# A change to a kernel

A Trainium2 kernel in Tile for eight cores. Each change is traced through the code before it is run; then its result is given, and at the end why.

## The inputs

From the reference program:

~~~python
kernel_name = 'mk_seq_postln_d1_jaxref_r8_2afdf5'
~~~

The reference program's inputs, by name, type and shape, before any split over the cores:

~~~text
L0_attn_mu: bfloat16 [4, 1024, 128]
L0_attn_Wq: bfloat16 [128, 128]
L0_attn_bq: bfloat16 [128]
L0_attn_Wk: bfloat16 [128, 128]
L0_attn_bk: bfloat16 [128]
L0_attn_Wv: bfloat16 [128, 128]
L0_attn_bv: bfloat16 [128]
L0_attn_Wm1: bfloat16 [256, 128]
L0_attn_bm1: bfloat16 [128]
L0_attn_Wm2: bfloat16 [128, 128]
L0_attn_bm2: bfloat16 [128]
L0_attn_Wo: bfloat16 [256, 128]
L0_attn_bo: bfloat16 [128]
L0_ffn_norm_scale: bfloat16 [128]
L0_ffn_w_router: bfloat16 [8, 128]
L0_ffn_w_up: bfloat16 [8, 512, 128]
L0_ffn_w_down: bfloat16 [8, 128, 256]
~~~

## The kernel

This version passes the check below.

~~~python
import numpy as np
import concourse.bass as bass
import concourse.tile as tile
from concourse import mybir
F32 = mybir.dt.float32
BF = mybir.dt.bfloat16
ALU = mybir.AluOpType
AF = mybir.ActivationFunctionType
SCALE = 1.0 / float(np.sqrt(128.0))
NEG = -1.0e30
EIGHT = ("core_a", "core_b", "hbm")
GROUP = [list(range(8))]
def input_shard_spec():
    return {
        "L0_attn_mu": (("core_a", "core_b"), None, None),
        "L0_ffn_w_up": (EIGHT, None, None),
        "L0_ffn_w_down": (EIGHT, None, None),
    }
def kernel(tc, ins, outs):
    nc = tc.nc
    out = outs[0]
    pid = nc.tensor.partition_id()
    h = nc.tensor.snap(pid % 2)
    mu = ins["L0_attn_mu"]
    A = lambda n: ins["L0_attn_" + n]
    Fi = lambda n: ins["L0_ffn_" + n]
    with (
        tc.sbuf_pool(name="const", bufs=1) as cp,
        tc.sbuf_pool(name="work", bufs=2) as wp,
        tc.sbuf_pool(name="work4", bufs=4) as wp4,
        tc.psum_pool(name="ps2", bufs=2) as ps2,
        tc.psum_pool(name="ps1", bufs=4) as ps1,
        tc.manual_schedule(),
    ):
        sp, pe, act, dve, pool = nc.sync, nc.tensor, nc.scalar, nc.vector, nc.gpsimd
        ct = lambda name, shape, dt=BF: cp.tile(shape, dt, name=name)
        mm = lambda name, shape, dt=F32: ps1.tile(shape, dt, name=name, tag="mm")
        def off(w):
            a = {0: 2, 1: 515, 2: 1, 3: 514, 4: 0}[w]
            return a + h * 514 if w % 2 == 0 else a - h * 513
        offs = [pe.snap(off(w)) for w in range(5)]
        offs_hi = [pe.snap(off(w) + 256) for w in range(5)]
        off_hi = offs_hi[0]
        moff = pe.snap(1 - h)
        mu_sb = ct("mu_sb", [128, 4, 2, 128])
        wq, wk, wv, wm2 = (ct(n, [128, 128]) for n in ("wq", "wk", "wv", "wm2"))
        wm1, wo = ct("wm1", [128, 2, 128]), ct("wo", [128, 2, 128])
        wup, wdn = ct("wup", [128, 2, 2, 128]), ct("wdn", [128, 256])
        wr, bo_row = ct("wr", [8, 128]), ct("bo_row", [1, 128])
        col = {n: ct("col_" + n, [128, 1]) for n in ("bq", "bm1", "bm2", "bv", "ns")}
        as_col = lambda v: v[:].rearrange("(p o) -> p o", o=1)
        mu_v = mu[0].rearrange("(B p r) d -> p B r d", p=128, r=2)
        sp.dma_start(out=mu_sb[:, 2:4], in_=mu_v[:, 2:4])
        sp.dma_start(out=wq[:], in_=A("Wq")[:, :])
        sp.dma_start(out=wk[:], in_=A("Wk")[:, :])
        sp.dma_start(out=mu_sb[:, 0:2], in_=mu_v[:, 0:2])
        sp.dma_start(out=wup[:], in_=Fi("w_up")[0].rearrange("(g p c) d -> p g c d", g=2, c=2))
        sp.dma_start(out=wdn[:], in_=Fi("w_down")[0])
        sp.dma_start(out=wv[:], in_=A("Wv")[:, :])
        sp.dma_start(out=wm2[:], in_=A("Wm2")[:, :])
        sp.dma_start(out=wo[:], in_=A("Wo").rearrange("(t p) d -> p t d", p=128))
        sp.dma_start(out=wm1[:], in_=A("Wm1").rearrange("(t p) d -> p t d", p=128))
        sp.dma_start(out=wr[:], in_=Fi("w_router")[:, :])
        sp.dma_start(out=bo_row[:], in_=A("bo")[:].rearrange("(o d) -> o d", o=1))
        junk = ct("junk", [128, 640])
        dve.memset(junk[:], 0.0)
        act.preload_act_table_set("exp_and_others")
        ident = ct("ident", [128, 128])
        pool.memset(ident[:], 0.0)
        pool.affine_select(out=ident[:], in_=ident[:], compare_op=ALU.not_equal, fill=1.0,
                           base=0, pattern=[[-1, 128]], channel_multiplier=1)
        X = ct("X", [128, 2 * 514])
        Xv = X[:].rearrange("d (r c) -> d r c", r=2)
        pool.memset(Xv[:, :, 0:2], 0.0)
        pool.dma_start(out=col["bq"][:], in_=as_col(A("bq")))
        pool.dma_start(out=col["ns"][:], in_=as_col(Fi("norm_scale")))
        f_ns = ct("f_ns", [128, 1], F32)
        mask = ct("mask", [128, 129])
        pool.memset(mask[:], 0.0)
        pool.affine_select(out=mask[:], in_=mask[:], compare_op=ALU.is_ge, fill=NEG,
                           base=0, pattern=[[-1, 129]], channel_multiplier=1)
        pool.tensor_copy(f_ns[:], col["ns"][:])
        pool.dma_start(out=col["bm1"][:], in_=as_col(A("bm1")))
        pool.dma_start(out=col["bm2"][:], in_=as_col(A("bm2")))
        pool.dma_start(out=col["bv"][:], in_=as_col(A("bv")))
        mh = ct("mh", [128, 2, 1], F32)
        pool.memset(mh[:], -0.5)
        vp = ct("vp", [128, 2, 4, 129])
        pool.memset(vp[:, :, :, 128:129], 1.0)
        ones = ct("ones", [1, 128])
        pool.memset(ones[:], 1.0)
        def warm(n, ap, first=0, cols=512):
            for _ in range(n):
                pe.matmul(ap[:, 0:cols], junk[:, bass.ds(first, 128)], junk[:, 0:cols], start=True, stop=True, skip_group_check=True)
        jt = mm("junkp", [128, 512])
        warm(1, jt[:], h)
        warm(1, jt[:])
        def mu_T(half):
            t = mm("tp", [128, 2, 256], BF)
            for r in range(2):
                for B in range(2):
                    pe.transpose(t[:, r, 128 * B : 128 * B + 128], mu_sb[:, 2 * half + B, r], ident[:])
            dve.tensor_copy(Xv[:, :, 2 + 256 * half : 258 + 256 * half], t[:])
        mu_T(1)
        wqkT, M, bqk, q2 = ct("wqkT", [128, 2, 128]), ct("M", [128, 128]), ct("bqk", [128, 1], F32), ct("q2", [128, 512])
        tk = mm("tp", [128, 2, 128], BF)
        pe.transpose(tk[:, 0], wq[:], ident[:])
        pe.transpose(tk[:, 1], wk[:], ident[:])
        act.copy(wqkT[:], tk[:])
        warm(1, jt[:], cols=256)
        mu_T(0)
        Mp = mm("Mp", [128, 512])
        pe.matmul(Mp[:, 0:128], wqkT[:, 0], wqkT[:, 1], start=True, stop=True)
        pe.matmul(Mp[:, 128:129], wqkT[:, 1], col["bq"][:], start=True, stop=True)
        act.copy(M[:], Mp[:, 0:128])
        dve.tensor_copy(bqk[:], Mp[:, 128:129])
        def qmm(half):
            cs = slice(256 * half, 256 * half + 256)
            qp = mm("qp", [128, 256])
            pe.matmul(qp[:], M[:], X[:, bass.ds(off_hi if half else offs[0], 256)], start=True, stop=True)
            if not half:
                act.activation(q2[:, cs], qp[:], AF.Identity, bias=bqk[:])
            else:
                dve.tensor_scalar(q2[:, cs], qp[:], bqk[:], None, ALU.add)
        S, M8, NM, EX, P, PT = {}, {}, {}, {}, {}, {}
        def scores(j):
            K = 128 * (j + 1)
            s = ps2.tile([128, 2, 512], F32, name="s") if j >= 2 else mm("s1", [128, 2, 256])
            S[j] = s[:, :, 0:K]
            lq = q2[:, 128 * j : 128 * j + 128]
            for r in range(2):
                pe.matmul(s[:, r, 0:K], lq, Xv[:, r, 2 : 2 + K], start=(j >= 2 or r == 0), stop=False, skip_group_check=True)
                m_ap = mask[:, 0:128] if r == 0 else mask[:, bass.ds(moff, 128)]
                pe.matmul(s[:, r, K - 128 : K], ident[:], m_ap, start=False, stop=True, skip_group_check=True)
        def top8(j):
            M8[j] = wp4.tile([128, 8], F32, name="m8")
            dve.max(M8[j][:], S[j])
            NM[j] = wp4.tile([128, 1], F32, name="nm")
            dve.tensor_scalar(NM[j][:], M8[j][:, 0:1], -SCALE, None, ALU.mult)
        def expo(j):
            EX[j] = wp4.tile([128, 2, 512], BF, name="ex")
            act.activation(EX[j][:, :, 0 : 128 * (j + 1)], S[j], AF.Exp, bias=NM[j][:], scale=SCALE)
        def select(j):
            K = 128 * (j + 1)
            P[j] = wp4.tile([128, 2, 512], BF, name="p")
            dve.scalar_tensor_tensor(P[j][:, :, 0:K], S[j], M8[j][:, 7:8], EX[j][:, :, 0:K], ALU.is_ge, ALU.mult)
        def ptrans_tile(js):
            t = ps2.tile([128, 2, 2, 512], BF, name="pt", tag="s")
            for i, j in enumerate(js):
                PT["ps", j] = t[:, i]
        def ptrans_mm(j):
            for r in range(2):
                for B in range(j + 1):
                    pe.transpose(PT["ps", j][:, r, 128 * B : 128 * B + 128], P[j][:, r, 128 * B : 128 * B + 128], ident[:])
        def ptrans_ev(j):
            K = 128 * (j + 1)
            PT[j] = wp4.tile([128, 2, 512], BF, name="pT")
            dve.tensor_copy(PT[j][:, :, 0:K], PT["ps", j][:, :, 0:K])
        z, st, mv = ct("z", [128, 4, 128], F32), ct("st", [128, 4, 6], F32), ct("mv", [128, 4, 2], F32)
        L = ct("L", [128, 4, 128], F32)
        GP = {}
        def pv_mm(j):
            g = GP[j]
            n = 0
            for r in range(2):
                for B in range(j + 1):
                    pe.matmul(g, PT[j][:, r, 128 * B : 128 * B + 128], vp[:, r, B], start=(n == 0), stop=(n == 2 * j + 1))
                    n += 1
        RZ = {}
        def recips(js):
            for j in js:
                RZ[j] = wp4.tile([128, 1], F32, name="rz")
                dve.reciprocal(RZ[j][:], GP[j][:, 128:129])
        def combine_z(j):
            dve.scalar_tensor_tensor(z[:, j], GP[j][:, 0:128], RZ[j][:], L[:, j], ALU.mult, ALU.add)
        def combine_s(js):
            for j in js:
                dve.bn_stats(st[:, j], z[:, j])
            for j in js:
                dve.bn_aggr(mv[:, j], st[:, j])
        R1, R2 = ct("r1", [128, 4, 1], F32), ct("r2", [128, 4, 1], F32)
        xn, xT, wgt = ct("xn", [128, 4, 128]), ct("xT", [128, 512]), ct("wgt", [128, 4, 8])
        wgtf = ct("wgtf", [128, 2, 1], F32)
        eps_rms, eps_ln = ct("eps_rms", [128, 1], F32), ct("eps_ln", [128, 1], F32)
        pool.memset(eps_rms[:], 1e-11)
        pool.memset(eps_ln[:], 1e-5)
        def norm1_r(j0, eng):
            js = slice(j0, j0 + 2)
            if eng is act:
                act.activation(R2[:, js], mv[:, js, 1:2], AF.Ln, bias=eps_rms[:], scale=1.0 + 1e-6)
                act.activation(R2[:, js], R2[:, js], AF.Exp, scale=-0.5)
            else:
                pool.tensor_scalar(R2[:, js], mv[:, js, 1:2], 1.0 + 1e-6, 1e-11, ALU.mult, ALU.add)
                pool.tensor_tensor(R2[:, js], R2[:, js], mh[:], ALU.pow)
        def norm1_x(j0):
            for j in (j0, j0 + 1):
                dve.tensor_scalar(xn[:, j], z[:, j], mv[:, j, 0:1], R2[:, j], ALU.subtract, ALU.mult)
        sil = ct("sil", [128, 4, 512])
        def local_mm(w, j0, pre):
            pe.matmul(pre, wm1[:, 0], X[:, bass.ds(offs[0] if j0 == 0 else off_hi, 256)], start=True, stop=False, skip_group_check=True)
            o_w = offs[w] if j0 == 0 else offs_hi[w]
            pe.matmul(pre, wm1[:, 1], X[:, bass.ds(o_w, 256)], start=False, stop=True, skip_group_check=True)
        def local_act(w, n, j0, pre):
            act.activation(sil[:, w - 1 : w - 1 + n, 128 * j0 : 128 * j0 + 256], pre, AF.Silu, bias=col["bm1"][:])
        wT, w2 = ct("wT", [128, 2, 128]), ct("w2", [128, 2, 128])
        def fuse_T():
            tw = mm("tp", [128, 2, 128], BF)
            pe.transpose(tw[:, 0], wv[:], ident[:])
            pe.transpose(tw[:, 1], wm2[:], ident[:])
            act.copy(wT[:], tw[:])
        def fuse_mm():
            wf = mm("wf", [128, 2, 128])
            pe.matmul(wf[:, 0], wT[:, 0], wo[:, 1], start=True, stop=True)
            pe.matmul(wf[:, 1], wT[:, 1], wo[:, 0], start=True, stop=True)
            act.copy(w2[:, 0], wf[:, 0])
            act.mul(w2[:, 1], wf[:, 1], 0.25)
        brow = ct("brow", [1, 128])
        def bias_row():
            bp = mm("bp", [1, 128])
            pe.matmul(bp[:], col["bm2"][:], wo[:, 0], start=True, stop=False)
            pe.matmul(bp[:], col["bv"][:], wo[:, 1], start=False, stop=False)
            pe.matmul(bp[:], ones[:, 0:1], bo_row[:], start=False, stop=True)
            act.copy(brow[:], bp[:])
        mine = ct("mine", [128, 6, 128])
        dv = wdn[:].rearrange("d (h c) -> d c h", c=2)
        def expert_up():
            tu = mm("tp", [128, 4, 128], BF)
            for i in range(4):
                pe.transpose(tu[:, i], wup[:, i // 2, i % 2], ident[:])
            act.activation(mine[:, 0:4], tu[:], AF.Copy, scale=f_ns[:])
        def expert_dn():
            td = mm("tp", [128, 2, 128], BF)
            for c in range(2):
                pe.transpose(td[:, c], dv[:, c], ident[:])
            act.mul(mine[:, 4:6], td[:], 0.5)
        def vprime(r):
            pvp = mm("pv", [128, 4, 128])
            for B in range(4):
                pe.matmul(pvp[:, B], Xv[:, r, 2 + 128 * B : 130 + 128 * B], w2[:, 0], start=True, stop=True)
            act.copy(vp[:, r, :, 0:128], pvp[:])
        expert_up()
        warm(1, jt[:], cols=256)
        qmm(1)
        qmm(0)
        expert_dn()
        scores(3)
        W = ct("W", [128, 8, 6, 128])
        with tc.collective(replica_groups=GROUP, shared_outs=[W[:]], sems=1) as cc:
            (recv,) = cc.sems
            inc = cc.remote_dma_broadcast_einops(W[:].rearrange("p e c d -> p e (c d)"), mine[:].rearrange("p c d -> p (c d)"),
                                                 remote_sem=recv, repeat="R p f -> S p R f")
            cc.wait_inc(recv, inc, acquire=[W[:]])
        fuse_T()
        scores(2)
        fuse_mm()
        vprime(0)
        vprime(1)
        bias_row()
        preA = [mm("pre", [128, 2, 256]) for _ in range(2)]
        scores(1)
        scores(0)
        top8(3)
        expo(3)
        top8(2)
        expo(2)
        top8(1)
        expo(1)
        top8(0)
        expo(0)
        act.preload_act_table_set("silu_and_others")
        warm(4, preA[1][:].rearrange("p w t -> p (w t)"))
        for i in range(2):
            for w in (1, 2):
                local_mm(2 * i + w, 2, preA[i][:, w - 1])
            local_act(2 * i + 1, 2, 2, preA[i][:])
        select(3)
        ptrans_tile((3, 2))
        ptrans_mm(3)
        select(2)
        ptrans_ev(3)
        ptrans_mm(2)
        ptrans_ev(2)
        select(1)
        g32 = mm("g", [128, 2, 129])
        GP[3], GP[2] = g32[:, 0], g32[:, 1]
        L_ps = mm("Lp", [128, 4, 128])
        def L_base(j0):
            lp = L_ps[:, j0 : j0 + 2]
            pe.matmul(lp, ident[:], mu_sb[:, j0 : j0 + 2, bass.ds(h, 1), :], start=True, stop=False, skip_group_check=True)
            pe.matmul(lp, ones[:], brow[:].unsqueeze(1).to_broadcast([1, 2, 128]), start=False, stop=False, skip_group_check=True)
        def L_part(w, j0):
            for B in (j0 + 1, j0):
                pe.matmul(L_ps[:, B], sil[:, w, 128 * B : 128 * B + 128], w2[:, 1], start=False, stop=(w == 3), skip_group_check=True)
        def L_evac(j0):
            act.copy(L[:, j0 : j0 + 2], L_ps[:, j0 : j0 + 2])
        L_base(2)
        for w in range(4):
            L_part(w, 2)
        L_evac(2)
        for j in (3, 2):
            pv_mm(j)
            recips((j,))
            combine_z(j)
        combine_s((3, 2))
        select(0)
        ptrans_tile((1, 0))
        ptrans_mm(1)
        ptrans_mm(0)
        norm1_r(2, pool)
        norm1_x(2)
        ptrans_ev(1)
        ptrans_ev(0)
        preB = ps2.tile([128, 2, 512], F32, name="preB", tag="s")
        preBv = preB[:].rearrange("p a (b t) -> p (a b) t", b=2)
        for w in range(1, 5):
            local_mm(w, 0, preBv[:, w - 1])
        local_act(1, 4, 0, preBv)
        g10 = mm("g", [128, 2, 129])
        GP[1], GP[0] = g10[:, 0], g10[:, 1]
        pv_mm(1)
        pv_mm(0)
        twr = mm("tp", [128, 8], BF)
        pe.transpose(twr[:], wr[:], ident[0:8, 0:8])
        wrT = ct("wrT", [128, 8])
        act.activation(wrT[:], twr[:], AF.Copy, scale=f_ns[:])
        def norm1_b(j0):
            js = slice(j0, j0 + 2)
            pool.tensor_scalar(R1[:, js], mv[:, js, 1:2], 0.25, 2.5e-6, ALU.mult, ALU.add)
            pool.tensor_tensor(R1[:, js], R1[:, js], mh[:], ALU.pow)
        def x_T(j0, eng):
            xt = mm("tp", [128, 256], BF)
            for i in range(2):
                pe.transpose(xt[:, 128 * i : 128 * i + 128], xn[:, j0 + i], ident[:])
            (act.copy if eng is act else dve.tensor_copy)(xT[:, 128 * j0 : 128 * j0 + 256], xt[:])
        def route(j0):
            lg = mm("lg", [128, 512])[:, 0:16].rearrange("p (j e) -> p j e", j=2)
            for i in range(2):
                j = j0 + i
                pe.matmul(lg[:, i], xT[:, 128 * j : 128 * j + 128], wrT[:], start=True, stop=True)
            l8 = wp.tile([128, 2, 8], F32, name="l8")
            for i in range(2):
                dve.max(l8[:, i], lg[:, i])
            nb = wp.tile([128, 2, 1], F32, name="nb")
            th = wp.tile([128, 2, 8], F32, name="th")
            for i in range(2):
                dve.tensor_scalar(nb[:, i], l8[:, i, 0:1], l8[:, i, 1:2], -0.5, ALU.add, ALU.mult)
                act.activation(th[:, i], lg[:, i], AF.Tanh, bias=nb[:, i])
            mk = wp.tile([128, 2, 8], F32, name="mk")
            dve.tensor_tensor(mk[:], lg[:], l8[:, :, 1:2].to_broadcast([128, 2, 8]), ALU.is_ge)
            def fin():
                if j0 == 2:
                    dve.scalar_tensor_tensor(wgtf[:], th[:, :, 0:1], 1.0, mk[:, :, 0:1], ALU.add, ALU.mult)
                dve.scalar_tensor_tensor(wgt[:, j0 : j0 + 2], th[:], 1.0, mk[:], ALU.add, ALU.mult)
            return fin
        y, SG, XW, HH, DG, XP, GT = {}, {}, {}, {}, {}, {}, {}
        def gates(j0, q, junk_n=0):
            xs = xT[:, 128 * j0 : 128 * j0 + 256]
            gp = GT[j0, q] = ps2.tile([128, 2, 2, 256], F32, name="s")
            warm(junk_n, gp[:, 0].rearrange("p c t -> p (c t)"))
            for i in range(2):
                for c in range(2):
                    pe.matmul(gp[:, i, c], W[:, 2 * q + i, 2 + c], xs, start=True, stop=True)
        def silu(j0, q):
            SG[j0, q] = ct(f"sg{j0}{q}", [128, 2, 2, 256])
            act.activation(SG[j0, q][:], GT[j0, q][:], AF.Silu)
        def diag(j0, q):
            dg = DG[j0, q] = ct(f"dg{j0}{q}", [128, 2, 2, 128])
            for i in range(2):
                if (j0, q, i) == (2, 0, 0):
                    for k in range(2):
                        dve.tensor_scalar(dg[:, i, k], ident[:], wgtf[:, k, 0:1], None, ALU.mult)
                    continue
                wv_ = wgt[:, j0 : j0 + 2, 2 * q + i : 2 * q + i + 1].to_broadcast([128, 2, 128])
                pool.affine_select(out=dg[:, i], in_=wv_, compare_op=ALU.is_equal, fill=0.0,
                                   base=0, pattern=[[0, 2], [-1, 128]], channel_multiplier=1)
        def weigh(j0, q):
            xp = XP[j0, q] = mm("xp", [128, 2, 256])
            for i in range(2):
                for k in range(2):
                    pe.matmul(xp[:, i, 128 * k : 128 * k + 128], xn[:, j0 + k], DG[j0, q][:, i, k], start=True, stop=True)
        def weigh_evac(j0, q):
            XW[j0, q] = wp.tile([128, 2, 256], BF, name="xw")
            act.copy(XW[j0, q][:], XP[j0, q][:])
        def ups(j0, q):
            for i in range(2):
                up = mm("up", [128, 2, 256])
                for c in range(2):
                    pe.matmul(up[:, c], W[:, 2 * q + i, c], XW[j0, q][:, i], start=True, stop=True)
                HH[j0, q, i] = wp4.tile([128, 2, 256], BF, name="hh")
                dve.tensor_tensor(HH[j0, q, i][:], up[:], SG[j0, q][:, i], ALU.mult)
        def ups_slot(j0, q, k):
            ts = slice(128 * k, 128 * k + 128)
            up = mm("up", [128, 2, 2, 128])
            for i in range(2):
                for c in range(2):
                    pe.matmul(up[:, i, c], W[:, 2 * q + i, c], XW[j0, q][:, i, ts], start=True, stop=True)
            t = HH["slot", k] = wp4.tile([128, 2, 2, 128], BF, name="hh")
            dve.tensor_tensor(t[:], up[:], SG[j0, q][:, :, :, ts], ALU.mult)
        def downs_slot(j0, q, k):
            for i in range(2):
                for c in range(2):
                    pe.matmul(y[j0][:, k], HH["slot", k][:, i, c], W[:, 2 * q + i, 4 + c],
                              start=False, stop=(i == 1 and c == 1), skip_group_check=True)
        def downs(j0, q):
            if q == 0:
                y[j0] = mm("y", [128, 2, 128])
            n = 0
            for k in range(2):
                for i in range(2):
                    for c in range(2):
                        pe.matmul(y[j0][:, k], HH[j0, q, i][:, c, 128 * k : 128 * k + 128], W[:, 2 * q + i, 4 + c],
                                  start=(q == 0 and n == 0), stop=(q == 3 and i == 1 and c == 1), skip_group_check=True)
                        n += 1
        o = ct("o", [128, 4, 128])
        every = {j0: ct(f"every{j0}", [128, 2, 8, 128]) for j0 in (0, 2)}
        out_v = out.rearrange("b (B p r) d -> p B b (r d)", p=128, r=2)
        z2, st2, mv2, r3 = ct("z2", [128, 4, 128], F32), ct("st2", [128, 4, 6], F32), ct("mv2", [128, 4, 2], F32), ct("r3", [128, 4, 1], F32)
        def norm2_z(j):
            dve.scalar_tensor_tensor(z2[:, j], z[:, j], R1[:, j], y[j // 2 * 2][:, j % 2], ALU.mult, ALU.add)
        def norm2_s(j):
            dve.bn_stats(st2[:, j], z2[:, j])
        def norm2_a(j):
            dve.bn_aggr(mv2[:, j], st2[:, j])
        def norm2_o(j):
            dve.tensor_scalar(o[:, j], z2[:, j], mv2[:, j, 0:1], r3[:, j], ALU.subtract, ALU.mult)
        x_T(2, act)
        L_base(0)
        for w in range(4):
            L_part(w, 0)
        L_evac(0)
        finA = route(2)
        gates(2, 0)
        silu(2, 0)
        gates(2, 1)
        finA()
        diag(2, 0)
        recips((1, 0))
        combine_z(1)
        combine_z(0)
        combine_s((1, 0))
        norm1_r(0, pool)
        diag(2, 1)
        weigh(2, 0)
        weigh_evac(2, 0)
        silu(2, 1)
        gates(2, 2)
        silu(2, 2)
        norm1_x(0)
        diag(2, 2)
        diag(2, 3)
        steps = [(j0, q) for j0 in (2, 0) for q in range(4)]
        with tc.collective(replica_groups=GROUP, shared_outs=[every[2][:], every[0][:]], sems=4) as cc:
            incs = {}
            def send(j):
                incs[j] = cc.remote_dma_broadcast_einops(every[j // 2 * 2][:, j % 2], o[:, j], remote_sem=cc.sems[j], repeat="R p f -> S p R f")
            def take(j):
                e = every[j // 2 * 2][:, j % 2]
                cc.wait_inc(cc.sems[j], incs[j], acquire=[e])
                sp.dma_start(out=out_v[:, j], in_=e.rearrange("p (b r) d -> p b (r d)", r=2))
            for n, (j0, q) in enumerate(steps):
                if n + 1 < len(steps):
                    weigh(*steps[n + 1])
                    weigh_evac(*steps[n + 1])
                if n + 3 < len(steps):
                    gates(*steps[n + 3])
                    silu(*steps[n + 3])
                if n < 7:
                    ups(j0, q)
                else:
                    ups_slot(j0, q, 0)
                    ups_slot(j0, q, 1)
                if n == 0:
                    x_T(0, act)
                    finB = route(0)
                    finB()
                    for q_ in range(4):
                        diag(0, q_)
                    norm1_b(2)
                    norm1_b(0)
                if n > 0:
                    downs(*steps[n - 1])
                if n == 4:
                    for f in (norm2_z, norm2_s, norm2_a):
                        f(2)
                        f(3)
                    pool.tensor_scalar(r3[:, 2:4], mv2[:, 2:4, 1:2], 1e-5, None, ALU.add)
                    pool.tensor_tensor(r3[:, 2:4], r3[:, 2:4], mh[:], ALU.pow)
                if n == 5:
                    for j in (2, 3):
                        norm2_o(j)
                        send(j)
            act.preload_act_table_set("natural_log_exp_and_others")
            take(2)
            take(3)
            for j in (0, 1):
                downs_slot(0, 3, j)
            for j in (0, 1):
                for f in (norm2_z, norm2_s, norm2_a):
                    f(j)
                act.activation(r3[:, j], mv2[:, j, 1:2], AF.Ln, bias=eps_ln[:])
                act.activation(r3[:, j], r3[:, j], AF.Exp, scale=-0.5)
            for j in (0, 1):
                norm2_o(j)
                send(j)
            take(0)
            take(1)
~~~

## The check

Each version is built for the chip and then run in the instruction-level simulator with its race detector on. The run must end, and the outputs must be finite and agree with the reference within bounds. A version can fail by a data race, a semaphore race, a deadlock, NaN or inf, wrong values, a read of memory that it has not written, or a refusal by the build. The simulator fills memory that was never written with NaN and refuses most reads of bytes that still belong to an earlier tile. Tile gives a tile its slot at its first write; tiles of one tag take their slots in the order in which the code first writes them, while other ready work may be reordered; a deadlock over slots is found when the kernel is built. The race detector takes semaphore waits and drains, with what follows from them, as order. Queue order serves between TensorE's matmuls and transposes, except in the row-tile case below; on another engine it does not order a compute instruction's write after an earlier compute instruction's read, whatever the distance. It also counts as data races, when nothing orders them, two engines on one PSUM bank and 32-partition quadrant, reads included; two matmuls from different row tiles of one tiling mode into one bank and quadrant; and two Pool instructions in which different Q7 cores both read or both write the same 16 partitions, the cores being counted from each operand's start partition. A wait on an engine's compute instruction covers its earlier compute instructions. Most reads of SBUF or PSUM bytes last written under another tensor's name are refused, padding included.

## Change 1, to the kernel above

~~~diff
--- before.py
+++ after.py
@@ -29,12 +29,17 @@
         tc.sbuf_pool(name="work", bufs=2) as wp,
         tc.sbuf_pool(name="work4", bufs=4) as wp4,
         tc.psum_pool(name="ps2", bufs=2) as ps2,
-        tc.psum_pool(name="ps1", bufs=4) as ps1,
+        tc.psum_pool(name="ps1", bufs=1) as ps1,
         tc.manual_schedule(),
     ):
         sp, pe, act, dve, pool = nc.sync, nc.tensor, nc.scalar, nc.vector, nc.gpsimd
         ct = lambda name, shape, dt=BF: cp.tile(shape, dt, name=name)
-        mm = lambda name, shape, dt=F32: ps1.tile(shape, dt, name=name, tag="mm")
+        rot = [0, 1, 2, 3]
+        def mm(name, shape, dt=F32, b=None):
+            if b is None:
+                b = rot.pop(0)
+                rot.append(b)
+            return ps1.tile(shape, dt, name=name, tag=f"b{b}")
         def off(w):
             a = {0: 2, 1: 515, 2: 1, 3: 514, 4: 0}[w]
             return a + h * 514 if w % 2 == 0 else a - h * 513
@@ -54,16 +59,18 @@
         sp.dma_start(out=wq[:], in_=A("Wq")[:, :])
         sp.dma_start(out=wk[:], in_=A("Wk")[:, :])
         sp.dma_start(out=mu_sb[:, 0:2], in_=mu_v[:, 0:2])
-        sp.dma_start(out=wup[:], in_=Fi("w_up")[0].rearrange("(g p c) d -> p g c d", g=2, c=2))
-        sp.dma_start(out=wdn[:], in_=Fi("w_down")[0])
         sp.dma_start(out=wv[:], in_=A("Wv")[:, :])
         sp.dma_start(out=wm2[:], in_=A("Wm2")[:, :])
         sp.dma_start(out=wo[:], in_=A("Wo").rearrange("(t p) d -> p t d", p=128))
+        sp.dma_start(out=wup[:], in_=Fi("w_up")[0].rearrange("(g p c) d -> p g c d", g=2, c=2))
+        sp.dma_start(out=wdn[:], in_=Fi("w_down")[0])
         sp.dma_start(out=wm1[:], in_=A("Wm1").rearrange("(t p) d -> p t d", p=128))
         sp.dma_start(out=wr[:], in_=Fi("w_router")[:, :])
-        sp.dma_start(out=bo_row[:], in_=A("bo")[:].rearrange("(o d) -> o d", o=1))
         junk = ct("junk", [128, 640])
         dve.memset(junk[:], 0.0)
+        for n in ("bm2", "bv", "bm1"):
+            act.dma_start(out=col[n][:], in_=as_col(A(n)))
+        act.dma_start(out=bo_row[:], in_=A("bo")[:].rearrange("(o d) -> o d", o=1))
         act.preload_act_table_set("exp_and_others")
         ident = ct("ident", [128, 128])
         pool.memset(ident[:], 0.0)
@@ -80,9 +87,6 @@
         pool.affine_select(out=mask[:], in_=mask[:], compare_op=ALU.is_ge, fill=NEG,
                            base=0, pattern=[[-1, 129]], channel_multiplier=1)
         pool.tensor_copy(f_ns[:], col["ns"][:])
-        pool.dma_start(out=col["bm1"][:], in_=as_col(A("bm1")))
-        pool.dma_start(out=col["bm2"][:], in_=as_col(A("bm2")))
-        pool.dma_start(out=col["bv"][:], in_=as_col(A("bv")))
         mh = ct("mh", [128, 2, 1], F32)
         pool.memset(mh[:], -0.5)
         vp = ct("vp", [128, 2, 4, 129])
@@ -125,7 +129,7 @@
         S, M8, NM, EX, P, PT = {}, {}, {}, {}, {}, {}
         def scores(j):
             K = 128 * (j + 1)
-            s = ps2.tile([128, 2, 512], F32, name="s") if j >= 2 else mm("s1", [128, 2, 256])
+            s = ps2.tile([128, 2, 512], F32, name="s") if j >= 2 else mm("s1", [128, 2, 256], b=2 - j)
             S[j] = s[:, :, 0:K]
             lq = q2[:, 128 * j : 128 * j + 128]
             for r in range(2):
@@ -215,12 +219,14 @@
             act.copy(w2[:, 0], wf[:, 0])
             act.mul(w2[:, 1], wf[:, 1], 0.25)
         brow = ct("brow", [1, 128])
-        def bias_row():
-            bp = mm("bp", [1, 128])
+        EV = {}
+        def bias_row_mm():
+            bp = EV["bp"] = mm("bp", [1, 128])
             pe.matmul(bp[:], col["bm2"][:], wo[:, 0], start=True, stop=False)
             pe.matmul(bp[:], col["bv"][:], wo[:, 1], start=False, stop=False)
             pe.matmul(bp[:], ones[:, 0:1], bo_row[:], start=False, stop=True)
-            act.copy(brow[:], bp[:])
+        def bias_row_ev():
+            act.copy(brow[:], EV["bp"][:])
         mine = ct("mine", [128, 6, 128])
         dv = wdn[:].rearrange("d (h c) -> d c h", c=2)
         def expert_up():
@@ -228,39 +234,44 @@
             for i in range(4):
                 pe.transpose(tu[:, i], wup[:, i // 2, i % 2], ident[:])
             act.activation(mine[:, 0:4], tu[:], AF.Copy, scale=f_ns[:])
-        def expert_dn():
-            td = mm("tp", [128, 2, 128], BF)
+        def expert_dn_T():
+            td = EV["td"] = mm("tp", [128, 2, 128], BF)
             for c in range(2):
                 pe.transpose(td[:, c], dv[:, c], ident[:])
-            act.mul(mine[:, 4:6], td[:], 0.5)
+        def expert_dn_ev():
+            act.mul(mine[:, 4:6], EV["td"][:], 0.5)
         def vprime(r):
-            pvp = mm("pv", [128, 4, 128])
+            pvp = mm("pv", [128, 4, 128], b=1 + r)
             for B in range(4):
-                pe.matmul(pvp[:, B], Xv[:, r, 2 + 128 * B : 130 + 128 * B], w2[:, 0], start=True, stop=True)
+                pe.matmul(pvp[:, B], Xv[:, r, 2 + 128 * B : 130 + 128 * B], w2[:, 0], start=True, stop=False, skip_group_check=True)
+            pe.matmul(pvp[:], ones[:], brow[:].unsqueeze(1).to_broadcast([1, 4, 128]), start=False, stop=True, skip_group_check=True)
             act.copy(vp[:, r, :, 0:128], pvp[:])
-        expert_up()
+        fuse_T()
         warm(1, jt[:], cols=256)
         qmm(1)
         qmm(0)
-        expert_dn()
+        fuse_mm()
+        expert_up()
         scores(3)
+        bias_row_mm()
+        bias_row_ev()
+        rot[:] = [3, 0, 1, 2]
+        expert_dn_T()
+        scores(2)
+        vprime(0)
+        vprime(1)
+        preA = [mm("pre", [128, 2, 256], b=3 * (1 - i)) for i in range(2)]
+        scores(1)
+        scores(0)
+        top8(3)
+        expo(3)
+        expert_dn_ev()
         W = ct("W", [128, 8, 6, 128])
         with tc.collective(replica_groups=GROUP, shared_outs=[W[:]], sems=1) as cc:
             (recv,) = cc.sems
             inc = cc.remote_dma_broadcast_einops(W[:].rearrange("p e c d -> p e (c d)"), mine[:].rearrange("p c d -> p (c d)"),
                                                  remote_sem=recv, repeat="R p f -> S p R f")
             cc.wait_inc(recv, inc, acquire=[W[:]])
-        fuse_T()
-        scores(2)
-        fuse_mm()
-        vprime(0)
-        vprime(1)
-        bias_row()
-        preA = [mm("pre", [128, 2, 256]) for _ in range(2)]
-        scores(1)
-        scores(0)
-        top8(3)
-        expo(3)
         top8(2)
         expo(2)
         top8(1)
@@ -268,11 +279,19 @@
         top8(0)
         expo(0)
         act.preload_act_table_set("silu_and_others")
-        warm(4, preA[1][:].rearrange("p w t -> p (w t)"))
+        warm(3, preA[0][:].rearrange("p w t -> p (w t)"))
         for i in range(2):
             for w in (1, 2):
                 local_mm(2 * i + w, 2, preA[i][:, w - 1])
             local_act(2 * i + 1, 2, 2, preA[i][:])
+        L_ps = mm("Lp", [128, 4, 128], b=3)
+        def L_base(j0):
+            pe.matmul(L_ps[:, j0 : j0 + 2], ident[:], mu_sb[:, j0 : j0 + 2, bass.ds(h, 1), :], start=True, stop=False, skip_group_check=True)
+        def L_part(w, j0):
+            for B in (j0 + 1, j0):
+                pe.matmul(L_ps[:, B], sil[:, w, 128 * B : 128 * B + 128], w2[:, 1], start=False, stop=(w == 3), skip_group_check=True)
+        def L_evac(j0):
+            act.copy(L[:, j0 : j0 + 2], L_ps[:, j0 : j0 + 2])
         select(3)
         ptrans_tile((3, 2))
         ptrans_mm(3)
@@ -281,45 +300,39 @@
         ptrans_mm(2)
         ptrans_ev(2)
         select(1)
-        g32 = mm("g", [128, 2, 129])
-        GP[3], GP[2] = g32[:, 0], g32[:, 1]
-        L_ps = mm("Lp", [128, 4, 128])
-        def L_base(j0):
-            lp = L_ps[:, j0 : j0 + 2]
-            pe.matmul(lp, ident[:], mu_sb[:, j0 : j0 + 2, bass.ds(h, 1), :], start=True, stop=False, skip_group_check=True)
-            pe.matmul(lp, ones[:], brow[:].unsqueeze(1).to_broadcast([1, 2, 128]), start=False, stop=False, skip_group_check=True)
-        def L_part(w, j0):
-            for B in (j0 + 1, j0):
-                pe.matmul(L_ps[:, B], sil[:, w, 128 * B : 128 * B + 128], w2[:, 1], start=False, stop=(w == 3), skip_group_check=True)
-        def L_evac(j0):
-            act.copy(L[:, j0 : j0 + 2], L_ps[:, j0 : j0 + 2])
+        select(0)
         L_base(2)
         for w in range(4):
             L_part(w, 2)
         L_evac(2)
         for j in (3, 2):
+            GP[j] = mm("g", [128, 129], b=3 - j)[:]
             pv_mm(j)
             recips((j,))
             combine_z(j)
-        combine_s((3, 2))
-        select(0)
+            dve.bn_stats(st[:, j], z[:, j])
+        for j in (3, 2):
+            dve.bn_aggr(mv[:, j], st[:, j])
+        norm1_r(2, pool)
         ptrans_tile((1, 0))
         ptrans_mm(1)
         ptrans_mm(0)
-        norm1_r(2, pool)
-        norm1_x(2)
-        ptrans_ev(1)
-        ptrans_ev(0)
         preB = ps2.tile([128, 2, 512], F32, name="preB", tag="s")
         preBv = preB[:].rearrange("p a (b t) -> p (a b) t", b=2)
         for w in range(1, 5):
             local_mm(w, 0, preBv[:, w - 1])
         local_act(1, 4, 0, preBv)
-        g10 = mm("g", [128, 2, 129])
+        ptrans_ev(1)
+        ptrans_ev(0)
+        norm1_x(2)
+        g10 = mm("g", [128, 2, 129], b=2)
         GP[1], GP[0] = g10[:, 0], g10[:, 1]
         pv_mm(1)
         pv_mm(0)
-        twr = mm("tp", [128, 8], BF)
+        L_base(0)
+        for w in range(4):
+            L_part(w, 0)
+        twr = mm("tp", [128, 8], BF, b=1)
         pe.transpose(twr[:], wr[:], ident[0:8, 0:8])
         wrT = ct("wrT", [128, 8])
         act.activation(wrT[:], twr[:], AF.Copy, scale=f_ns[:])
@@ -328,12 +341,12 @@
             pool.tensor_scalar(R1[:, js], mv[:, js, 1:2], 0.25, 2.5e-6, ALU.mult, ALU.add)
             pool.tensor_tensor(R1[:, js], R1[:, js], mh[:], ALU.pow)
         def x_T(j0, eng):
-            xt = mm("tp", [128, 256], BF)
+            xt = mm("tp", [128, 256], BF, b=0 if j0 else None)
             for i in range(2):
                 pe.transpose(xt[:, 128 * i : 128 * i + 128], xn[:, j0 + i], ident[:])
             (act.copy if eng is act else dve.tensor_copy)(xT[:, 128 * j0 : 128 * j0 + 256], xt[:])
         def route(j0):
-            lg = mm("lg", [128, 512])[:, 0:16].rearrange("p (j e) -> p j e", j=2)
+            lg = mm("lg", [128, 512], b=1 if j0 else None)[:, 0:16].rearrange("p (j e) -> p j e", j=2)
             for i in range(2):
                 j = j0 + i
                 pe.matmul(lg[:, i], xT[:, 128 * j : 128 * j + 128], wrT[:], start=True, stop=True)
@@ -378,9 +391,9 @@
             for i in range(2):
                 for k in range(2):
                     pe.matmul(xp[:, i, 128 * k : 128 * k + 128], xn[:, j0 + k], DG[j0, q][:, i, k], start=True, stop=True)
-        def weigh_evac(j0, q):
+        def weigh_evac(j0, q, eng):
             XW[j0, q] = wp.tile([128, 2, 256], BF, name="xw")
-            act.copy(XW[j0, q][:], XP[j0, q][:])
+            (act.copy if eng is act else dve.tensor_copy)(XW[j0, q][:], XP[j0, q][:])
         def ups(j0, q):
             for i in range(2):
                 up = mm("up", [128, 2, 256])
@@ -403,7 +416,7 @@
                               start=False, stop=(i == 1 and c == 1), skip_group_check=True)
         def downs(j0, q):
             if q == 0:
-                y[j0] = mm("y", [128, 2, 128])
+                y[j0] = Y[:, j0 : j0 + 2]
             n = 0
             for k in range(2):
                 for i in range(2):
@@ -423,31 +436,30 @@
             dve.bn_aggr(mv2[:, j], st2[:, j])
         def norm2_o(j):
             dve.tensor_scalar(o[:, j], z2[:, j], mv2[:, j, 0:1], r3[:, j], ALU.subtract, ALU.mult)
-        x_T(2, act)
-        L_base(0)
-        for w in range(4):
-            L_part(w, 0)
+        x_T(2, dve)
         L_evac(0)
         finA = route(2)
         gates(2, 0)
         silu(2, 0)
         gates(2, 1)
-        finA()
-        diag(2, 0)
         recips((1, 0))
         combine_z(1)
         combine_z(0)
+        finA()
+        rot[:] = [3, 1, 2]
+        diag(2, 0)
         combine_s((1, 0))
+        diag(2, 1)
         norm1_r(0, pool)
-        diag(2, 1)
         weigh(2, 0)
-        weigh_evac(2, 0)
+        weigh_evac(2, 0, dve)
         silu(2, 1)
         gates(2, 2)
         silu(2, 2)
         norm1_x(0)
         diag(2, 2)
         diag(2, 3)
+        Y = mm("y", [128, 4, 128], b=0)
         steps = [(j0, q) for j0 in (2, 0) for q in range(4)]
         with tc.collective(replica_groups=GROUP, shared_outs=[every[2][:], every[0][:]], sems=4) as cc:
             incs = {}
@@ -460,15 +472,16 @@
             for n, (j0, q) in enumerate(steps):
                 if n + 1 < len(steps):
                     weigh(*steps[n + 1])
-                    weigh_evac(*steps[n + 1])
-                if n + 3 < len(steps):
-                    gates(*steps[n + 3])
-                    silu(*steps[n + 3])
                 if n < 7:
                     ups(j0, q)
                 else:
                     ups_slot(j0, q, 0)
                     ups_slot(j0, q, 1)
+                if n + 1 < len(steps):
+                    weigh_evac(*steps[n + 1], dve if n == 0 else act)
+                if n + 3 < len(steps):
+                    gates(*steps[n + 3])
+                    silu(*steps[n + 3])
                 if n == 0:
                     x_T(0, act)
                     finB = route(0)
~~~

### Trace

1. The hunks, in order.
- `ps1` goes to `bufs=1`; `mm` takes tags `b0`..`b3`, one bank each, from `rot` or `b=`.
- DMA order changes; `bm2`, `bv`, `bm1`, `bo_row` load from the `act` queue, and three Pool DMAs go.
- `scores`: `s1` on `b=2-j`.
- `bias_row` and `expert_dn` split into matmul and evacuation halves.
- `vprime`: tag `b1+r`, four matmuls with `start=True, stop=False`, then a `brow` matmul with `start=False` over all of `pvp`.
- The prologue is reordered; `preA` on b3 and b0; the `W` collective moves after `expo(3)`.
- `L_ps` on b3; `L_base` loses its `brow` matmul; `GP[3]` on b0, `GP[2]` on b1, `g10` b2, `twr` b1; `L_base(0)` moves up.
- `x_T(2)` b0, `route(2)` b1; `weigh_evac` takes an engine.
- `y[j0]` becomes a slice of one tile `Y` on b0; `rot` becomes `[3, 1, 2]`; the step loop is reordered.

2. PSUM space. `ps2` tag `s`: 2 slots of `[128,2,512]` fp32, 4096 bytes each, 4 banks. The b tags: the largest tile is 512 fp32, 2048 bytes, so 4 banks. The total is 8 of 8.

3. The `act` DMAs. Source and destination are both bf16, as on the SP loads of the same tensors, so no cast is asked of a hardware-descriptor queue. `col["bm2"]`, `col["bv"]` and `bo_row` are written before `bias_row_mm` reads them, and Tile waits on those DMAs.

4. Prologue tags. `jt` b0, `mu_T(1)` b1, `tk` b2, `mu_T(0)` b3, `Mp` b0. Question: `warm(1, jt[:], cols=256)` follows `fuse_T()`, after `Mp` is first written; can `Mp` take b0 while `jt` still has a writer to come? In the printed code `warm(1, jt[:], cols=256)` appears twice: once before `mu_T(0)`, and once after `fuse_T()`, which is after the `Mp` matmuls.

5. Following that. With four shared slots, `jt` stayed live through that late warm while `Mp` took another slot. Now `jt` and `Mp` both carry tag `b0`: `rot` pops 0 (`jt`), 1 (`t` of `mu_T(1)`), 2 (`tk`), 3 (`t` of `mu_T(0)`), 0 (`Mp`). The single slot of `b0` is released only after the last accessor of `jt`, which is the late warm matmul on PE.

6. What stands before that warm on PE. Program order is: `Mp` matmuls, the two `fuse_T` transposes into `tw` (b1), then `warm(1, jt[:], cols=256)`. The first write of `Mp` needs the b0 slot, which needs the late warm done. The late warm has no data dependence on `Mp`: it reads `junk` and writes `jt`. The kernel sits inside `tc.manual_schedule()`. If that keeps program order on PE, the warm stays behind the `Mp` matmul, and the `Mp` matmul waits for the release that follows the warm: a cycle. If ready work may be moved ahead, the warm runs first and the cycle dissolves. The name and the hand-ordered emission point to fixed order, while the check states that other ready work may be reordered. This stays open; the rest is traced for both cases.

7. Later tags. `tw` b1, `qp(1)` b2, `qp(0)` b3, `wf` b0, `tu` b1, `bp` b2, then `rot=[3,0,1,2]` gives `td` b3. `vprime` uses b1 and b2; `scores(1)` b1, `scores(0)` b2, each after the `act.copy` of `pvp`. `td` is read by `expert_dn_ev` after `expo(3)`; `preA[0]` (b3) is first written by `warm(3, ...)` later still. `L_ps` b3 follows `local_act` of `preA[0]`. `GP[3]` b0 follows `preA[1]`; `GP[2]` b1 follows `select(1)`; `g10` b2 follows `select(0)`, now moved up. `twr` b1 follows `combine_z(2)`; `xt` b0; `lg` b1 follows the `wrT` activation. `XP(2,0)` b3 follows `L_evac(0)`. Each predecessor's last reader precedes the successor's first write.

8. Step loop tags. At n=0: `XP(2,1)` b1, `up` b2, `up` b3, `weigh_evac` reads b1, `xt` b1, `lg` b2. At n=1: `XP` b3, `up` b1, `up` b2, evacuation of b3. At n=2 the same pattern repeats, three pops per trip. At n=6 likewise; at n=7 `ups_slot` takes b3 and b1. No tile is overtaken by a later tile of its tag. `Y` takes b0 at `downs(2,0)`, n=1, after `x_T(2)`. `downs(0,0)` at n=5 has `start=True`, after `norm2_z(2)` and `norm2_z(3)` at n=4 read the finished half; clearing bits leaves that data intact.

9. `vprime` accumulation. `pvp` is `[128,4,128]` fp32, exactly one bank, all four quadrants. The Trainium skill's page "PSUM — Partial Sum Buffer" states that a first matmul clears the written bits of the whole bank on the quadrants it writes, and that a later matmul without the flag overwrites where the bit is clear.
- B=0: clear bank, set columns 0–127.
- B=1: clear bank, set 128–255.
- B=2: clear, set 256–383.
- B=3: clear, set 384–511.
Then `pe.matmul(pvp[:], ones[:], brow..., start=False)` adds on 384–511 only and overwrites columns 0–383 with `brow`. So `vp[:, r, 0:3, 0:128]` holds just the bias row, for both r. `pv_mm(j)` reads `vp[:, r, B]` for B ≤ j, so the attention term becomes `brow` alone for j=0,1,2 and loses most keys for j=3. Values stay finite; `skip_group_check=True` removes the group check. This is wrong output on every schedule that runs.

10. The remaining places. The bias move is itself sound, since normalised weights sum to one. `L_base(0)` with `start=True` follows `L_evac(2)`, and its parts accumulate on 0–255 only. `GP[1]` finishes before `GP[0]` starts in `g10`. `x_T(2, dve)` and `weigh_evac(..., dve)` read PSUM and write SBUF, which VectorE may do. `mine` is complete at `expert_dn_ev` before the broadcast reads it.

11. Weighing. Two faults. Step 9 is certain once the run happens. Steps 5–6 come earlier, at build time: `Mp` needs b0 while `jt` has a later write behind it on the same PE queue. The kernel is ordered by hand under `manual_schedule`, with warm-up matmuls placed at chosen points, which only serve their purpose if order is kept; with order kept the slot cycle is found when the kernel is built and the simulator never reaches `vprime`. The forecast is a deadlock over slot b0, with wrong values from `vprime` as the outcome if the late warm is moved ahead.

Verdict before the run: it deadlocks (chance of passing: 2 in 100).

### Result

The version deadlocked.

~~~text
concourse.bass_interp.DeadlockException: Deadlock detected!
Tile Mp_193 (needed by I-194, InstMatmult from kernel.py::117) is waiting for a slot of tag 'b0' of pool 'ps1' (bufs=1); all of that tag's slots are held by junkp_169.
If the tiles on a line above must be live at the same time, raise bufs= for their tag or give some of them another tag.
Core 0, ins I-195, InstMatmult from kernel.py::118 deadlocked waiting for instruction I-194, InstMatmult from kernel.py::117 to start in instruction I-195
Core 0, ins I-196, InstTensorCopy from kernel.py::119 deadlocked waiting for instruction I-195, InstMatmult from kernel.py::118 to complete in instruction I-196
Core 0, ins I-196, InstTensorCopy from kernel.py::119 deadlocked waiting for instruction I-194, InstMatmult from kernel.py::117 to complete in instruction I-196
Core 0, ins I-197, InstTensorCopy from kernel.py::120 deadlocked waiting for instruction I-195, InstMatmult from kernel.py::118 to complete in instruction I-197
Core 0, ins I-197, InstTensorCopy from kernel.py::120 deadlocked waiting for instruction I-196, InstTensorCopy from kernel.py::119 to complete in instruction I-197
Core 0, ins I-218, InstMatmult from kernel.py::212 deadlocked waiting for instruction I-195, InstMatmult from kernel.py::118 to start in instruction I-218
Core 0, ins I-219, InstMatmult from kernel.py::213 deadlocked waiting for instruction I-218, InstMatmult from kernel.py::212 to start in instruction I-219
Core 0, ins I-220, InstTensorCopy from kernel.py::214 deadlocked waiting for instruction I-219, InstMatmult from kernel.py::213 to complete in instruction I-220
Core 0, ins I-220, InstTensorCopy from kernel.py::214 deadlocked waiting for instruction I-218, InstMatmult from kernel.py::212 to complete in instruction I-220
Core 0, ins I-220, InstTensorCopy from kernel.py::214 deadlocked waiting for instruction I-196, InstTensorCopy from 
~~~

## Trying a fix

Steps 5 and 6 found this deadlock: I-194 needs `b0` for Mp_193, but junkp_169 holds it until the late warm; the cut message's other lines follow. That warm needs another tile, `b2` being idle. Step 9's `start=True` fault in `vprime` is mended too.

~~~diff
--- before.py
+++ after.py
@@ -244,9 +244,9 @@
             pvp = mm("pv", [128, 4, 128], b=1 + r)
             for B in range(4):
-                pe.matmul(pvp[:, B], Xv[:, r, 2 + 128 * B : 130 + 128 * B], w2[:, 0], start=True, stop=False, skip_group_check=True)
+                pe.matmul(pvp[:, B], Xv[:, r, 2 + 128 * B : 130 + 128 * B], w2[:, 0], start=(B == 0), stop=False, skip_group_check=True)
             pe.matmul(pvp[:], ones[:], brow[:].unsqueeze(1).to_broadcast([1, 4, 128]), start=False, stop=True, skip_group_check=True)
             act.copy(vp[:, r, :, 0:128], pvp[:])
         fuse_T()
-        warm(1, jt[:], cols=256)
+        warm(1, mm("junkq", [128, 512], b=2)[:], cols=256)
         qmm(1)
         qmm(0)
~~~

The last use of `jt` now precedes `Mp`. The new tile takes `b2` after `tk` is copied and before `qp`, without moving `rot`; PSUM stays at eight banks. In `vprime` one clear serves the bank, three blocks overwrite clear bits, and the `brow` matmul adds everywhere. The main risk is another slot cycle or a numeric fault later that the first deadlock hid; the later tags, followed in order, show none, so a pass is likely. Chance of passing: 85 in 100.

The patched version passed the check.

The pass confirms that the two edits together suffice; no run tested the `vprime` hunk alone, so the loss in step 9 is not shown by a run, and the patched version was not run on a chip. The slot cycle is cured, since the lifetimes of `jt` and `Mp` no longer overlap. The late warm-up is kept; the first `qp` now also follows `junkq` on `b2`.

## Why change 1 failed

The rule comes from the check: a tile takes its slot at its first write, so with one slot per tag the next tile's first write waits for the holder's last access, and that access must not in turn wait for that write. Here both are TensorE instructions kept in code order, with the write first. A junk tile that nobody reads counts too. Before the change, four shared slots of tag `mm` let `jt` stay live while `Mp` took another. For `vprime`, written bits are cleared over the whole bank on the quadrants written, so where one later matmul adds onto several blocks of a bank on the same quadrants, no block after the first may carry `start=True`.

On a chip. The build stops while the instructions are being ordered, so no program exists and nothing reaches a chip.

The trace in hindsight. Steps 4 and 5 decided it, and step 11 ranked it first. Step 6 left open whether `tc.manual_schedule()` keeps order; the waits "to start" between matmuls settle that TensorE order was kept.

Step 3 is false in "as on the SP loads of the same tensors": only `bo_row` was loaded from `sp`, while `bm1`, `bm2` and `bv` were loaded from the Pool queue, which may cast; the slip did not bear on the result.

To carry over. When tiles are given fewer slots to share, as when a multi-slot PSUM tag is split into one-slot tags, list the tiles of each tag in order and check that the last access of each, warm-up matmuls into a junk tile included, does not wait, through data or engine order, for the first write of the tile that takes its slot. Under `tc.manual_schedule()`, if both are on TensorE, that access must be written first.
